# A change to a kernel

A Trainium2 kernel in raw Bass. Each change is traced through the code before it is run; then its result is given, and at the end why.

## The inputs

From the reference program:

~~~python
kernel_name = 'mk_conv_attn_hybrid_d4_conv_nchw384_r4_3f19fc'
~~~

The reference program's inputs, by name, type and shape:

~~~text
x: float32 [16, 96, 16, 16]
L0_conv_qkv_w: float32 [288, 96]
L0_conv_proj_w: float32 [96, 96]
L0_conv_proj_b: float32 [96]
L1_conv_Wq: float32 [96, 96]
L1_conv_Wk: float32 [96, 96]
L1_conv_Wv: float32 [96, 96]
L1_conv_head_w: float32 [6, 6]
L1_conv_gamma: float32 [6]
L1_conv_beta: float32 [6]
L1_conv_projW: float32 [96, 96]
L1_conv_projb: float32 [96]
L2_attn_w_attn: float32 [96, 288]
L2_attn_w_proj: float32 [96, 96]
L2_ffn_W1: float32 [384, 96]
L2_ffn_b1: float32 [384]
L2_ffn_W2: float32 [96, 384]
L2_ffn_b2: float32 [96]
L3_attn_qkv_w: float32 [288, 96]
L3_attn_qkv_b: float32 [288]
L3_attn_out_w: float32 [96, 96]
L3_attn_out_b: float32 [96]
L3_ffn_gate_w: float32 [96, 4]
L3_ffn_gate_b: float32 [4]
L3_ffn_w1: float32 [4, 96, 384]
L3_ffn_b1: float32 [4, 384]
L3_ffn_w2: float32 [4, 384, 96]
L3_ffn_b2: float32 [4, 96]
~~~

## The kernel

This version passes the check below. Parts that the changes do not touch are left out, as marked.

~~~python
import numpy as np
from contextlib import ExitStack
import concourse.bass as bass
from concourse import mybir
F32 = mybir.dt.float32
BF16 = mybir.dt.bfloat16
F32R = mybir.dt.float32r
ALU = mybir.AluOpType
ACT = mybir.ActivationFunctionType
AX = mybir.AxisListType
B, C, HH, WW = 16, 96, 16, 16
N = HH * WW
P = 128
NT = B * N // P
TPI = N // P
# ... lines 16 to 21 left out
NJ = HID // P
NG = 5
GI = B // NG
GT = GI * N
# ... lines 26 to 29 left out
START = 1
TR0 = 3
NEG = -1e30
ONE = C
# ... lines 34 to 61 left out
def hybrid_kernel(nc, x_d, w96_d, w128_d, out_d):
    ctx = ExitStack()
    with ctx:
        def sb(name, shape, dt=F32):
            return ctx.enter_context(nc.sbuf_tensor(name, shape, dt))
        sems = {}
        def sg(name):
            if name not in sems:
                sems[name] = ctx.enter_context(nc.semaphore(name))
            return sems[name]
        def own(l, what):
            return sg(f"l1_{what}" if l == 1 else f"causal_{what}")
        def upto(l, what, count):
            return own(l, what), count + (LOOP_ADDS[what] if l == 3 else 0)
        mix_d = nc.dram_tensor("l1_mix", [B, NH, N, HD], F32, kind="Internal").ap()
# ... lines 77 to 79 left out
        xc = sb("xc", [C, B * N])
        xn = sb("xn", [P, (B + 2) * N])
        tok_all = sb("tok", [P, TPI + NT, C])
        tok = tok_all[:, TPI:, :]
# ... lines 84 to 86 left out
        big = sb("big", [P, NJ * NG * GT])
# ... lines 88 to 92 left out
        chmv = sb("chmv", [P, NT, 2])
# ... lines 94 to 100 left out
        nmax = sb("nmax", [P, 2, 2, TPI])
        orec = sb("orec", [P, B + 1, TPI, NH])
        ob = sb("ob", [P, TPI, C])
# ... lines 104 to 111 stand in the diff
        ssq = sb("ssq", [P, 2, NH])
        var = sb("var", [P, 2, NH])
# ... lines 114 to 120 stand in the diff
            return w96[0:rows, a:b]
        def wb(name, rows=P):
            a, b = C128[name]
            return w128[0:rows, a:b]
        ident = wb("ident")
# ... lines 126 to 131 left out
        l0_xt = big[:, 0:NT * C].rearrange("p (t c) -> p t c", c=C)
        l0_bd = big[:, NT * C:NT * C + B * bd_w]
        l0_at = big[0:B * M, NT * C + B * bd_w:NT * C + B * bd_w + B * N]
# ... lines 135 to 140 left out
        pr2 = sb("pr2", [C, B, M, M])
        s64 = sb("s64", [C, 6, B * M])
        stft = sb("stft", [B * M, C])
# ... lines 144 to 149 stand in the diff
        NS = NE * NJ
        NB = B * N // 512
        w2hl = nc.alloc_sbuf_tensor_at("w2hl", [P, 2, NS * C], F32R, offset=big_at)
        hhl = nc.alloc_sbuf_tensor_at("hhl", [P, 4, 2, 512], F32R, offset=big_at + 2304 * 4)
        gates = big[0:C, 6400:6400 + 4096].rearrange("p (b e t) -> p b e t", b=2, e=NE)
        ytmp = big[0:C, 10496:10496 + 1024].rearrange("p (b t) -> p b t", b=2)
# ... lines 156 to 170 left out
        def _(sp):
            half = B * N // 4
            for i in range(4):
                sp.dma_start(xc[:, i * half:(i + 1) * half], x_d[:, i * half:(i + 1) * half]).then_inc(sg(f"x_loaded{i}"), 16)
            sp.dma_start(w128[:, :], w128_d).then_inc(sg("w128_loaded"), 16)
            sp.dma_start(w96[:, :], w96_d).then_inc(sg("w96_loaded"), 16)
            flat = mix_d.rearrange("i g q d -> (i g q d)").rearrange("(t p c) -> p t c", p=P, c=C)
            def stack(l, n, par):
                sp.wait_ge(*upto(l, "hi", n + 1))
                for t, (hq, hk) in enumerate(((0, 0), (0, 1), (1, 0), (1, 1))):
                    if t == 1:
                        sp.wait_ge(*upto(l, "lo", n + 1))
                    parts = hl[:, par, :, :, :].rearrange("c a h x -> c (a h) x")[:, hq:hk + 3:hk + 2 - hq, :]
                    for hh in range(2):
                        r0 = hh * 4 * HD + t * HD
# ... lines 186 to 207 stand in the diff
                for par in range(2):
                    sp.wait_ge(*upto(l, f"stacked{par}", STK * (B // 2 + 1)))
            def load_gates(t):
                sp.dma_start(gates[:, t % 2], gate_d[:, t * 512:(t + 1) * 512].unsqueeze(0).broadcast_to([C, NE, 512])).then_inc(sg(f"moe_gates{t % 2}"), 16)
            sp.wait_ge(sg("moe_gate_t"), 1)
            sp.dma_start(gate_d.rearrange("e (t k) -> (e t) k", k=P), gate_t).then_inc(sg("moe_gate_stored"), 16)
            sp.wait_ge(sg("moe_gate_stored"), 16)
            load_gates(0)
            load_gates(1)
            for t in range(NB):
                sp.wait_ge(sg("moe_sum"), NE * (t + 1))
                sp.dma_start(out_d[:, t * 512:(t + 1) * 512], xc[:, t * 512:(t + 1) * 512]).then_inc(sg("stored"), 16)
                if t + 2 < NB:
                    load_gates(t + 2)
            sp.wait_ge(sg("stored"), 16 * NB)
        @block.gpsimd
        def _(pool):
            nc.gpsimd.memset(ones[:, :], 1.0).then_inc(sg("ones_set"), 1)
            nc.gpsimd.memset(l0_bd, 0.0).then_inc(sg("bd_zeroed"), 1)
            nc.gpsimd.memset(xn[:, B * N:], 1.0).then_inc(sg("pad_set"), 1)
            pool.wait_ge(sg("pad_set"), 1)
            pool.sem_inc(sg("zeroed"), START)
            for n, t in enumerate((qh[C:P], xn[C:P, 0:B * N], xb[C:P], kh[C:P], oc[C:P], vh[:, :, :, :, :], qk[:, :, :, :, :].bitcast(F32),
                      tok_all[:, 0:TPI, :], on_all[:, 0:TPI, :])):
                pool.wait_ge(sg("zeroed"), START + n)
# ... lines 233 to 239 stand in the diff
            pool.wait_ge(sg("w128_loaded"), 16)
            nc.gpsimd.tensor_copy(identb[:, :], ident).then_inc(sg("bf_consts"), 1)
            nc.gpsimd.tensor_copy(maskb[:, :], wb("mask")).then_inc(sg("bf_consts"), 1)
            pool.wait_ge(sg("pad_set"), 1)
            def stage(l, n, par):
                pool.wait_ge(sg("pad_set"), 1)
                nc.gpsimd.tensor_copy(xb[0:C, par, :], xn[0:C, bass.ds(n * N, N)]).then_inc(own(l, "xb"), 1)
            def mix(l, n, par):
                pool.wait_ge(sg("l1_q_sb"), n + 1)
                for g in range(NH):
                    last = nc.gpsimd.tensor_tensor(qh[0:C, par, g, :], qs[:, :], wa("l1_hw", C)[:, g:g + 1].broadcast_to([C, N]), ALU.mult)
# ... lines 251 to 256 left out
            def square_sums(m):
# ... lines 258 to 264 left out
                link(nc.gpsimd.tensor_scalar(esq[:, :, :], esq[:, :, :], float(N // 2), None, ALU.mult))
                link(nc.gpsimd.tensor_tensor(esq[:, :, :], esq[:, :, :], e[:, :, :, 2], ALU.add))
                link(nc.gpsimd.tensor_tensor(esq[:, :, 0], esq[:, :, 0], esq[:, :, 1], ALU.add))
                link(nc.gpsimd.tensor_tensor(esq[:, :, 0], esq[:, :, 0], rec, ALU.mult))
                link(nc.gpsimd.tensor_tensor(esq[:, :, 0], esq[:, :, 0], rec, ALU.mult))
                nc.gpsimd.tensor_tensor(ssq[:, m % 2, :], esq[:, 0:NH, 0], esq[:, NH:, 0], ALU.add).then_inc(sg("l1_ssq"), 1)
            def scale_outputs(m):
# ... lines 272 to 274 left out
                link(nc.gpsimd.tensor_tensor(rs, rs, wb("l1_gamma"), ALU.mult))
                link(nc.gpsimd.tensor_scalar(add, rs, -1.0 / N, None, ALU.mult))
                link(nc.gpsimd.tensor_tensor(add, add, wb("l1_beta"), ALU.add))
# ... lines 278 to 290 stand in the diff
                if l == 1:
                    pool.wait_ge(sg("l0_res"), 8)
                    nc.gpsimd.memset(et[:, 3:NH], 1.0).then_inc(sg("et_set"), 1)
                for n in range(2):
                    if l != 2:
                        pool.wait_ge(sg(f"l{l}_xn"), n + 1 if l == 1 else 1)
                        stage(l, n, n)
# ... lines 298 to 301 left out
                if l == 3:
                    nc.gpsimd.tensor_copy(w2hl[:, 0, :], wb("f3_w2")).then_inc(sg("f3_w2hi"), 1)
                    pool.wait_ge(sg("f3_w2hi"), 1)
                    nc.gpsimd.tensor_tensor(w2hl[:, 1, :], wb("f3_w2"), w2hl[:, 0, :].bitcast(F32), ALU.subtract).then_inc(sg("f3_w2lo"), 1)
                if l == 1:
                    pool.wait_ge(sg("l1_v_ps"), 1)
                    stage(l, 2, 0)
                    for i in range(B):
# ... lines 310 to 337 stand in the diff
                            pool.wait_ge(*upto(l, "v_ps", i + 1))
                            stage(l, i + 2, par)
                if l == 1:
                    nc.gpsimd.tensor_copy(w1hl[:, 0, :], wa("f3_w1")).then_inc(sg("f3_whi"), 1)
                    pool.wait_ge(sg("f3_whi"), 1)
                    nc.gpsimd.tensor_tensor(w1hl[:, 1, :], wa("f3_w1"), w1hl[:, 0, :].bitcast(F32), ALU.subtract).then_inc(sg("f3_wlo"), 1)
                if l == 3:
                    pool.wait_ge(*upto(l, "et0", START + 3 * B))
                    pool.wait_ge(*upto(l, "et1", START + 3 * B))
                    pool.wait_ge(*upto(l, "added", B + 1 + START))
# ... lines 348 to 365 left out
        def _(act):
            for name in ["l1_et0", "l1_et1", "causal_et1"]:
                act.sem_inc(sg(name), START)
# ... lines 369 to 371 left out
            def norm_tail(name):
                norm_sqrt(name, P, NT)
                act.wait_ge(sg("norm_scale"), TURN[name] // 8 + 1)
                for g in range(9):
                    if g < 8:
                        t = 4 * g + 3
                        nc.scalar.activation(on[:, t, :], tok[:, t, :], ACT.Identity, bias=st[:, 6, t:t + 1],
                                             scale=st[:, 5, t:t + 1]).then_inc(sg("ln_ta"), 1)
                    if g >= 1:
                        act.wait_ge(sg("ln_t_ps"), TURN[name] + g)
                        nc.scalar.activation(xn[0:C, (g - 1) * 512:g * 512], ps[0:C, 4 + (g - 1) % 4, :], ACT.Copy).then_inc(sg("xn_copied"), 1)
            norm_sqrt("gn0", C, B)
            for g in range(8):
                act.wait_ge(sg("l0_xt_ps"), g + 1)
                nc.scalar.activation(l0_xt[:, g * 4:(g + 1) * 4, :], ps[:, 4 + g % 2, 0:4 * C].rearrange("p (t c) -> p t c", c=C),
                                     ACT.Copy).then_inc(sg("l0_xt"), 1)
            act.wait_ge(sg("l0_dve"), L0_DVE["l0_logit"])
            nc.scalar.activation(aff[:, :, :], a0[:, :, :], ACT.Exp, scale=C ** -0.5).then_inc(sg("l0_act"), 1)
            nc.scalar.activation(st[:, 5, :], st[:, 4, :], ACT.Exp, scale=-C ** -0.5).then_inc(sg("l0_act"), 1)
            act.wait_ge(sg("l0_ps"), L0_PS["l0_qkv_ps"])
            nc.scalar.activation(qkv0[:, :, :], ps[0:C, 2, 0:3 * B * M].rearrange("p (a b) -> p a b", a=3), ACT.Copy).then_inc(sg("l0_act"), 1)
            act.wait_ge(sg("l0_dve"), L0_DVE["l0_sc"])
            nc.scalar.activation(pr2[:, :, :, :], pr[:, :, :, :], ACT.Exp, scale=(C // H0) ** -0.5).then_inc(sg("l0_act"), 1)
            act.wait_ge(sg("l0_ps"), L0_PS["l0_proj_ps"])
            nc.scalar.activation(s64[:, 5, :], ps[0:C, 0, 0:B * M], ACT.Identity, bias=wa("l0_pb", C)).then_inc(sg("l0_act"), 1)
            act.wait_ge(sg("l0_ps"), L0_PS["l0_stft_ps"])
            nc.scalar.activation(stft[:, :], ps[0:B * M, 1, 0:C], ACT.Copy).then_inc(sg("l0_act"), 1)
            for g in range(8):
                act.wait_ge(sg("l0_at_ps"), g + 1)
                nc.scalar.activation(l0_at[:, g * 512:(g + 1) * 512], ps[0:B * M, 4 + g % 2, :], ACT.Copy).then_inc(sg("l0_at"), 1)
            def copy_probs(l, k, h, hh):
                w = len(blocks(l)) * P
                act.wait_ge(*upto(l, "tr", TR0 + 2 * k + hh + 1))
                nc.scalar.activation(et[:, h, 0:w], ps[:, 4 + hh, 0:w], ACT.Copy).then_inc(own(l, f"et{hh}"), 1)
# ... lines 406 to 417 left out
            def queries(l, n, par, m=0):
                act.wait_ge(*upto(l, "q_ps", n + 1))
                if l == 1:
                    if not isinstance(n, int) or n > 0:
                        act.wait_ge(sg("l1_qmix"), n)
                    nc.scalar.activation(qs[:, :], ps[0:C, 7, 0:N], ACT.Copy, scale=QS).then_inc(sg("l1_q_sb"), 1)
                    nc.scalar.activation(kh[0:C, par, :], ps[0:C, 7, N:2 * N], ACT.Copy).then_inc(sg("l1_k_sb"), 1)
                else:
                    if not isinstance(n, int) or l == 3:
                        act.wait_ge(*upto(l, f"stacked{par}", m * STK))
                    nc.scalar.activation(hl[:, par, :, 0, :], ps[0:C, 7, :].rearrange("p (a t) -> p a t", a=2), ACT.Copy).then_inc(own(l, "hi"), 1)
            def outputs_to_sbuf(l, i):
                act.wait_ge(*upto(l, "av", i + 2))
                nc.scalar.activation(ots[0:C, :, :], ps[0:C, 6, :].rearrange("p (a t) -> p a t", a=2), ACT.Copy).then_inc(own(l, "ot"), 1)
# ... lines 432 to 458 stand in the diff
                    act.wait_ge(sg("l1_var"), m + 1)
                    rs = sca[:, m % 2, 0, :]
                    nc.scalar.activation(rs, var[:, m % 2, :], ACT.Ln).then_inc(sg("l1_logs"), 1)
                    logs[0] += 1
                    act.wait_ge(sg("l1_logs"), logs[0])
                    nc.scalar.activation(rs, rs, ACT.Exp, scale=-0.5).then_inc(sg("l1_rs"), 1)
            for l in (1, 2, 3):
# ... lines 466 to 473 left out
                if l != 2:
                    queries(l, 0, 0)
                    queries(l, 1, 1)
                if l != 2:
                    exps(l, 0, 0, 0)
                def unit(j, k, i):
                    u, par = j % 3, j // 3
                    if l > 1 and u == 2:
                        outputs_by_channel(l, i - 1)
                    if l > 1 or k + 1 < 3 * B:
# ... lines 484 to 497 stand in the diff
                        copy_probs(l, k, 2 * u, 0)
                    if l == 1 or u != 0:
                        copy_probs(l, k, 2 * u + 1, 1)
                    if l == 1 and u == 1:
                        inverse_root(i)
# ... lines 503 to 509 left out
                            unit(j, it * 6 + j, it * 2 + j // 3)
                outputs_to_sbuf(l, B - 1)
# ... lines 512 to 525 stand in the diff
                        n = HID // NG
                        nc.scalar.activation(wa("f2_w1", C)[:, g * n:(g + 1) * n], wa("f2_w1", C)[:, g * n:(g + 1) * n], ACT.Sign,
                                             bias=s64[:, 1, g:g + 1]).then_inc(sg("f2_w1s"), 1)
                    for g in range(NG):
                        n = C // NG
                        v = wb("f2_w2").rearrange("p (j o) -> p j o", j=NJ)[:, :, g * n:(g + 1) * n]
                        nc.scalar.activation(v, v, ACT.Sign, bias=amax[:, 3, g:g + 1]).then_inc(sg("f2_w2s"), 1)
                    norm_tail("lnf2")
                    act.sem_inc(sg("f2_y1"), 6)
                    for step in F2_ACT:
                        g = int(step[1])
                        if step[0] == "c":
                            for b in range(2):
                                for j in range(NJ):
                                    act.wait_ge(sg("f2_y1_ps"), g * 6 + (b * NJ + j + 1))
                                    nc.scalar.activation(y1[:, j, g * GT + b * (GT // 2):g * GT + (b + 1) * (GT // 2)], ps[:, b * NJ + j, 0:GT // 2],
                                                         ACT.Copy).then_inc(sg("f2_y1"), 1)
# ... lines 543 to 545 left out
            for g in range(8):
                act.wait_ge(sg("xres_ps"), g + 1)
                nc.scalar.activation(xc[:, g * 512:(g + 1) * 512], ps[0:C, g % 4, :], ACT.Copy).then_inc(sg("xres"), 1)
            norm_tail("lnf3")
            def split_high(t):
                if t >= 2:
                    act.wait_ge(sg("moe_h_ps"), NS * (t - 1))
                nc.scalar.activation(xhl[:, t % 2, 0, :], xn[:, t * 512:(t + 1) * 512], ACT.Copy).then_inc(sg("moe_xhi"), 1)
# ... lines 554 to 559 left out
            nc.scalar.activation(gate[:, 1, :, :], gate[:, 0, :, :], ACT.Exp).then_inc(sg("f3_gexp"), 1)
# ... lines 561 to 571 left out
        def _(pe):
            for name in ["l1_tr", "causal_tr"]:
                pe.sem_inc(sg(name), TR0)
            mm = nc.tensor.matmul
            def group_sums(name):
                pe.wait_ge(sg("gn_mv"), NORM[name])
                mm(ps[0:C, 0, 0:B], wb("avg3", C), chmv[0:C, 0:B, 0], start=True, stop=True).then_inc(sg("gn_mg"), 1)
                pe.wait_ge(sg("gn_e"), NORM[name])
                mm(ps[0:C, 0, B:2 * B], wb("avg3", C), st[0:C, 1, 0:B], start=True, stop=True).then_inc(sg("gn_vg"), 1)
# ... lines 581 to 601 left out
                    last = nc.tensor.transpose(ps[:, 4 + g % 2, t * C:(t + 1) * C], xn[0:C, a:a + P], wb("ident", C)[:, 0:C])
# ... lines 603 to 625 left out
            mm(ps[0:C, 0, 0:B * M], wa("l0_p", C), s64[:, 4, :], start=True, stop=True).then_inc(sg("l0_ps"), 1)
            pe.wait_ge(sg("l0_act"), L0_ACT["l0_stf2"])
            nc.tensor.transpose(ps[0:B * M, 1, 0:C], s64[:, 5, :], wb("ident", C)[:, 0:C]).then_inc(sg("l0_ps"), 1)
# ... lines 629 to 636 left out
            for g in range(8):
# ... lines 638 to 640 left out
                mm(ps[0:C, 2 + g % 2, :], stft[:, :], l0_at[:, g * 512:(g + 1) * 512], start=True, stop=True).then_inc(sg("l0_out_ps"), 1)
# ... lines 642 to 660 left out
            def project_qk(l, n, par):
                pe.wait_ge(*upto(l, "xb", n + 1))
                if not isinstance(n, int) or n >= 2:
                    pe.wait_ge(*upto(l, "v_sb", n - 1))
                    parts_ready(l, n - 1)
                mm(ps[0:C, 7, 0:N], wa(f"l{l}_q"), xb[:, par, :], start=True, stop=True)
                mm(ps[0:C, 7, N:2 * N], wa(f"l{l}_k"), xb[:, par, :], start=True, stop=True).then_inc(own(l, "q_ps"), 1)
            def parts_ready(l, n):
                for what in ("q_sb", "k_sb") if l == 1 else ("hi", "lo"):
                    if l == 1:
                        pe.wait_ge(sg(f"l1_{what}"), n + 1)
                    else:
                        pe.wait_ge(*upto(l, what, n + 1))
            def project_v(l, n, par):
                for t in range(TPI):
                    last = mm(ps[:, 7, t * C:(t + 1) * C], xb[:, par, t * P:(t + 1) * P], wa(f"l{l}_v"), start=True, stop=True)
                last.then_inc(own(l, "v_ps"), 1)
# ... lines 678 to 682 left out
                        last = nc.tensor.transpose(ps[:, 6, a:a + C], ots[0:C, g, q * P:(q + 1) * P], wb("ident", C)[:, 0:C])
# ... lines 684 to 694 left out
            def weigh_values(l, par, g):
                for tc in range(TPI):
                    q0 = 0 if l == 1 or tc == 0 else P
                    for r in range(3):
                        last = mm(ps[32 * r:32 * (r + 1), 6, g * N + q0:(g + 1) * N], vh[:, par, tc, 3 * g + r, :],
# ... lines 700 to 707 left out
            def output_sums(m, copied):
                if 0 <= m < B:
                    pe.wait_ge(sg("l1_ot"), copied)
                    pe.wait_ge(sg("l1_ssq"), m + 1)
# ... lines 712 to 754 stand in the diff
                    pe.wait_ge(sg("l0_res"), 8)
                if l == 3:
# ... lines 757 to 763 left out
                if l != 2:
                    mm(ps[0:C, 6, :], ident[:, 0:C], xn[:, B * N:(B + 2) * N], start=True, stop=True)
                    project_qk(l, 0, 0)
# ... lines 767 to 773 left out
                def unit(j, k, i):
# ... lines 775 to 780 left out
                    if u == 0:
                        for hh in range(2):
                            pe.wait_ge(*upto(l, f"et{hh}", START + k))
                        weigh_values(l, npar, 1).then_inc(own(l, "av"), 1)
                    if l > 1 and u == 0:
                        pe.wait_ge(sg("causal_added"), i + (LOOP_ADDS["added"] if l == 3 else 0) + START)
                        project_qk(l, i + 2, par)
                    for hh in range(2):
# ... lines 789 to 792 left out
                        pe.wait_ge(*upto(l, f"et{hh}", START + k))
                        for b, (qc, tc) in enumerate(blocks(l)):
                            last = nc.tensor.transpose(ps[:, 4 + hh, b * P:(b + 1) * P], ee[:, u, hh, qc, tc * P:(tc + 1) * P], ident)
# ... lines 796 to 806 stand in the diff
                        if l == 1:
                            output_sums(i - 2, i + 1)
# ... lines 809 to 828 stand in the diff
                        else:
                            pe.wait_ge(*upto(l, "oc", i + 1))
# ... lines 831 to 840 left out
                for hh in range(2):
                    pe.wait_ge(*upto(l, f"et{hh}", START + 3 * B))
                weigh_values(l, (B - 1) % 2, 1).then_inc(own(l, "av"), 1)
                if l == 1:
                    output_sums(B - 2, B + 1)
                outputs(l, B - 1)
# ... lines 847 to 871 stand in the diff
                    project_outputs(l, B - 1)
                if l > 1:
# ... lines 874 to 876 left out
                    parts_ready(l, B + 1)
                    pe.wait_ge(*upto(l, "added", B + 1 + START))
                if l == 2:
                    pe.wait_ge(sg("f2_wsum"), 2)
                    mm(ps[0:C, 0, 0:NG], ones[0:C, 0:C], s64[:, 0, 0:NG], start=True, stop=True)
                    mm(ps[:, 1, 0:NG], ones[:, :], amax[:, 2, :], start=True, stop=True).then_inc(sg("f2_wtot"), 1)
# ... lines 883 to 948 left out
            nc.tensor.transpose(ps[:, 0, P:2 * P], gate[:, 0, :, :].rearrange("p t e -> p (t e)"), ident).then_inc(sg("moe_gate_ps"), 1)
# ... lines 950 to 956 left out
        def _(dve):
            dve.sem_inc(sg("causal_et0"), START)
            dve.sem_inc(sg("causal_added"), START)
# ... lines 960 to 989 left out
            def token_stats(tiles):
                for t in tiles:
                    last = V.bn_stats(chst[:, t, :], tok[:, t, :])
                link(last)
                for t in tiles:
                    last = V.bn_aggr(chmv[:, t, :], chst[:, t, :])
                return last
# ... lines 997 to 1014 left out
            V.tensor_scalar(stf[:, :], stf[:, :], 1.0 / (SB * SB), None, ALU.mult).then_inc(sg("l0_dve"), 1)
# ... lines 1016 to 1019 left out
            V.tensor_tensor(a0[:, :, :], lg, last_dim(st[:, 4, :], M), ALU.subtract).then_inc(sg("l0_dve"), 1)
# ... lines 1021 to 1024 left out
            V.tensor_tensor(aff[:, :, :], aff[:, :, :], last_dim(st[:, 7, :], M), ALU.mult).then_inc(sg("l0_dve"), 1)
# ... lines 1026 to 1034 left out
            V.tensor_tensor(s64[:, 2, :], ps[0:C, 3, 0:B * M], s64[:, 1, :], ALU.mult).then_inc(sg("l0_dve"), 1)
            dve.wait_ge(sg("l0_act"), L0_ACT["l0_qkv"])
            q0, k0, v0 = (qkv0[:, a, :].rearrange("p (i m) -> p i m", m=M) for a in range(3))
            V.tensor_tensor(pr[:, :, :, :], last_dim(q0, M), mid_dim(k0, 2, M), ALU.mult).then_inc(sg("l0_dve"), 1)
# ... lines 1039 to 1043 left out
            V.tensor_tensor(pr_f, sc, last_dim(s64[:, 3, :], M), ALU.subtract).then_inc(sg("l0_dve"), 1)
# ... lines 1045 to 1050 left out
            for g in range(8):
                dve.wait_ge(sg("l0_out_ps"), g + 1)
                V.tensor_tensor(xc[:, g * 512:(g + 1) * 512], ps[0:C, 2 + g % 2, :], xc[:, g * 512:(g + 1) * 512], ALU.add).then_inc(sg("l0_res"), 1)
# ... lines 1054 to 1064 left out
            def keys(l, n, par, m=0):
                if l > 1:
                    dve.wait_ge(*upto(l, "hi", n + 1))
                    if not isinstance(n, int) or l == 3:
                        dve.wait_ge(*upto(l, f"stacked{par}", m * STK))
                    V.tensor_tensor(hl[:, par, :, 1, :], ps[0:C, 7, :].rearrange("p (a t) -> p a t", a=2), hl[:, par, :, 0, :].bitcast(F32), ALU.subtract).then_inc(own(l, "lo"), 1)
            def values(l, n, par):
                dve.wait_ge(*upto(l, "v_ps", n + 1))
                if not isinstance(n, int) or n > 0:
                    dve.wait_ge(*upto(l, "av", n))
                src = ps[:, 7, 0:TPI * C].rearrange("p (t h d) -> p t h d", t=TPI, d=HD)
                V.tensor_copy(vh[:, par, :, :, 0:HD], src).then_inc(own(l, "v_sb"), 1)
            def normalise_outputs(l, i):
# ... lines 1078 to 1083 left out
                for q in range(TPI):
# ... lines 1085 to 1088 left out
                    last = V.tensor_tensor(dst.rearrange("p (h d) -> p h d", d=HD), src[:, q, :, 0:HD], last_dim(rec[:, q, :], HD), ALU.mult)
                last.then_inc(own(l, "on" if l > 1 else "added"), 1)
            def add_outputs(l, i):
                dve.wait_ge(*upto(l, "out_ps", i + 2))
                tv = tok_all[:, bass.ds(i * TPI + TPI, TPI), :]
                V.tensor_tensor(tv, ps[:, 7, 0:TPI * C].rearrange("p (t c) -> p t c", c=C), tv, ALU.add).then_inc(own(l, "added"), 1)
            def variance(m):
                if 0 <= m < B:
                    dve.wait_ge(sg("l1_ssq_ps"), m + 1)
                    if m >= 2:
                        dve.wait_ge(sg("l1_out"), m - 1)
# ... lines 1100 to 1115 stand in the diff
                    dve.wait_ge(sg("l1_xn"), B)
                    link(V.tensor_tensor(st[0:C, 7, 0:B], chmv[0:C, 0:B, 0], st[0:C, 5, 0:B], ALU.mult))
                    link(V.tensor_tensor(st[0:C, 7, 0:B], st[0:C, 7, 0:B], st[0:C, 6, 0:B], ALU.add))
                    link(V.tensor_scalar(st[0:C, 7, 0:B], st[0:C, 7, 0:B], float(N), None, ALU.mult))
# ... lines 1120 to 1122 left out
                if l != 2:
                    w = 2 if l == 1 else 3
                    V.tensor_scalar(wa(f"l{w}_q"), wa(f"l{w}_q"), QS, None, ALU.mult).then_inc(sg(f"l{w}_wq"), 1)
                    keys(l, 0, 0)
                    values(l, 0, 0)
# ... lines 1128 to 1130 left out
                def unit(j, k, i):
# ... lines 1132 to 1141 left out
                    if l > 1 and u == 0:
                        copy_probs(0)
                        keys(l, i + 2, par, it + 1)
                        copy_probs(1)
                    if l > 1 and u == 1:
                        values(l, i + 1, npar)
# ... lines 1148 to 1150 left out
                    if l == 1:
                        dve.wait_ge(sg("l1_exp"), 2 * k + 2)
                        if u == 0 and i >= 2:
                            dve.wait_ge(sg("l1_ssq"), i - 1)
                        for hh in range(2):
# ... lines 1156 to 1174 stand in the diff
                            unit(i % 2 * 3 + u, 3 * i + u, i)
                else:
# ... lines 1177 to 1179 left out
                normalise_outputs(l, B - 1)
                if l > 1:
# ... lines 1182 to 1196 stand in the diff
                    w2v = wb("f2_w2").rearrange("p (j o) -> p j o", j=NJ)
                    for j in range(NJ):
# ... lines 1199 to 1202 left out
                    V.tensor_scalar(s64[:, 1, 0:NG], ps[0:C, 0, 0:NG], -1.0 / (n1 * C), None, ALU.mult)
                    V.tensor_scalar(amax[:, 3, :], ps[:, 1, 0:NG], -1.0 / (n2 * HID), None, ALU.mult).then_inc(sg("f2_z"), 1)
                    V.memset(wa("f2_w1", C)[:, NG * n1:HID], 0.0).then_inc(sg("f2_w1z"), 1)
# ... lines 1206 to 1213 left out
                    for step in F2_DVE:
# ... lines 1215 to 1224 left out
                        elif what == "y":
                            if g == 0:
                                dve.wait_ge(sg("f2_w2s"), NG)
                            for b in range(2):
                                dve.wait_ge(sg("f2_y2_ps"), 2 * g + b + 1)
                                t0 = g * 6 + b * 3
                                V.tensor_tensor(y2[:, t0:t0 + 3, :], ps[:, 6 + b, 0:3 * C].rearrange("p (t c) -> p t c", c=C),
                                                mid_dim(wb("f2_b2"), 1, 3), ALU.add).then_inc(sg("f2_y2"), 1)
# ... lines 1233 to 1242 left out
            for t in range(2):
                dve.wait_ge(sg("moe_xhi"), t + 1)
                V.tensor_tensor(xhl[:, t, 1, :], xn[:, t * 512:(t + 1) * 512], xhl[:, t, 0, :].bitcast(F32), ALU.subtract).then_inc(sg("moe_x"), 1)
# ... lines 1246 to 1249 left out
            V.tensor_tensor(gl, gp, last_dim(st[:, 0, :], NE), ALU.subtract).then_inc(sg("f3_gl"), 1)
# ... lines 1251 to 1276 left out
            V.tensor_tensor(by_expert, ge, last_dim(st[:, 1, :], NE), ALU.mult).then_inc(sg("f3_gate"), 1)
            def split_low(t):
                dve.wait_ge(sg("moe_xhi"), t + 1)
                V.tensor_tensor(xhl[:, t % 2, 1, :], xn[:, t * 512:(t + 1) * 512], xhl[:, t % 2, 0, :].bitcast(F32), ALU.subtract).then_inc(sg("moe_x"), 1)
# ... lines 1281 to 1355 left out
~~~

## The check

Each version is built for the chip and then run in the instruction-level simulator with its race detector on. The run must end, and the outputs must be finite and agree with the reference within bounds. A version can fail by a data race, a semaphore race, a deadlock, NaN or inf, wrong values, a read of memory that it has not written, or a refusal by the build. The simulator fills memory that was never written with NaN and refuses most reads of bytes that still belong to an earlier tile.

## Change 1, to the kernel above

~~~diff
--- before.py
+++ after.py
@@ -104,8 +104,7 @@
         oc = sb("oc", [P, N])
         ee = sb("ee", [P, 3, 2, TPI, N])
         ots = sb("ots", [P, 2, N])
-        mixin = sb("mixin", [P, 2, TPI, C])
-        mixt = sb("mixt", [P, N])
+        onn = sb("onn", [P, 2, 4, C])
         w1hl = sb("w1hl", [P, 2, NE * HID], F32R)
         est = sb("est", [P, 2, TPI, NH, 6])
         esq = sb("esq", [P, TPI * NH, 2])
@@ -114,7 +113,7 @@
         eps = sb("eps", [P, 1])
         vsum = sb("vsum", [P, 2, C])
         sca = sb("sca", [P, 2, 2, NH])
-        lnr = sb("lnr", [P, TPI])
+        lnr = sb("lnr", [P, 2, 4])
         ps = ctx.enter_context(nc.psum_tensor("ps", [P, 8, 512], F32))
         def wa(name, rows=P):
             a, b = C96[name]
@@ -144,6 +143,7 @@
         xsr = big[0:C, 2048:2048 + B * P].rearrange("p (i r) -> p i r", r=P)
         et = big[:, 4096:4096 + NH * 2 * N].rearrange("p (h x) -> p h x", h=NH)
         xt = big[:, 4096:4096 + NT * C].rearrange("p (t c) -> p t c", c=C)
+        mixt = big[:, 10240:10240 + 1024].rearrange("p (a t) -> p a t", a=2)
         qh = big[:, 7168:7168 + 2 * NH * N].rearrange("p (a h t) -> p a h t", a=2, h=NH)
         y1 = big[:, :].rearrange("p (j t) -> p j t", j=NJ)
         y2 = on
@@ -186,22 +186,18 @@
                         sp.dma_start(qk[r0:r0 + HD, par, :, :, :].bitcast(F32),
                                      parts[hh * (C // 2):(hh + 1) * (C // 2)].bitcast(F32)).then_inc(own(l, f"stacked{par}"), 16)
             for m in range(B):
-                if m >= B - 4 and m < B - 2:
-                    stack(2, m - (B - 4), m % 2)
                 sp.wait_ge(sg("l1_out"), m + 1)
                 for q in range(TPI):
                     sp.dma_start(mix_d[m, :, q * P:(q + 1) * P, :].rearrange("g q d -> q g d"),
                                  on1[:, q, m + 1, :].rearrange("p (g d) -> p g d", d=HD)).then_inc(sg("l1_stored"), 16)
                 sp.wait_ge(sg("l1_stored"), 16 * TPI * (m + 1))
-                if m >= 2:
-                    sp.wait_ge(sg("l1_mt_ps"), m - 1)
-                sp.dma_start(mixin[:, m % 2, :, :], flat[:, m * TPI:(m + 1) * TPI, :]).then_inc(sg(f"l1_mixed{m % 2}"), 16)
-            for par in range(2):
-                sp.wait_ge(sg(f"l1_mixed{par}"), 16 * (B // 2))
+                sp.dma_start(tok[:, m * TPI:(m + 1) * TPI, :], flat[:, m * TPI:(m + 1) * TPI, :]).then_inc(sg(f"l1_mixed{m % 2}"), 16)
             for l in (2, 3):
-                if l == 3:
-                    stack(l, 0, 0)
-                    stack(l, 1, 1)
+                stack(l, 0, 0)
+                stack(l, 1, 1)
+                if l == 2:
+                    for par in range(2):
+                        sp.wait_ge(sg(f"l1_mixed{par}"), 16 * (B // 2))
                 with sp.Fori(0, B // 2) as it:
                     for par in range(2):
                         stack(l, it * 2 + (par + 2), par)
@@ -233,7 +229,7 @@
                 nc.gpsimd.memset(t, 0.0).then_inc(sg("zeroed"), 1)
             pool.wait_ge(sg("zeroed"), START + 9)
             for n, t in enumerate((xn[ONE:ONE + 1, :], xb[ONE:ONE + 1, :, :], oc[ONE:ONE + 1, :], vh[:, :, :, :, HD:HD + 1],
-                                   mixt[C:P, :])):
+                                   mixt[C:P, :, :])):
                 nc.gpsimd.memset(t, 1.0).then_inc(sg("ones_rows"), 1)
                 pool.wait_ge(sg("ones_rows"), n + 1)
             nc.gpsimd.memset(eps[:, :], 1e-5).then_inc(sg("eps_set"), 1)
@@ -278,13 +274,13 @@
                 nc.gpsimd.tensor_tensor(o, o, mid_dim(last_dim(rs, HD), 1, TPI), ALU.mult)
                 link(nc.gpsimd.tensor_tensor(vo, vo, last_dim(add, HD), ALU.mult))
                 nc.gpsimd.tensor_tensor(o, o, mid_dim(vo, 1, TPI), ALU.add).then_inc(sg("l1_out"), 1)
-            def normed_tokens(m):
-                pool.wait_ge(sg("l1_scale"), m + 1)
-                if m >= 1:
-                    pool.wait_ge(sg("l1_t_ps"), m)
-                for t in range(TPI):
-                    last = nc.gpsimd.tensor_scalar(ob[:, t, :], tok[:, m * TPI + t, :], chmv[:, m * TPI + t, 0:1], lnr[:, t:t + 1],
-                                                   ALU.subtract, ALU.mult)
+            def normed_tokens(g):
+                pool.wait_ge(sg("l1_scale"), g + 1)
+                if g >= 2:
+                    pool.wait_ge(sg("l1_t_ps"), g - 1)
+                for t in range(2, 4):
+                    a = g * 4 + t
+                    last = nc.gpsimd.tensor_scalar(onn[:, g % 2, t, :], tok[:, a, :], chmv[:, a, 0:1], lnr[:, g % 2, t:t + 1], ALU.subtract, ALU.mult)
                 last.then_inc(sg("l1_normed"), 1)
             for l in (1, 2, 3):
                 pool.wait_ge(sg("w96_loaded"), 16)
@@ -310,28 +306,26 @@
                         pool.wait_ge(sg("l1_s_ps"), i * 3 + 3)
                         if i + 2 < B:
                             mix(l, i + 2, i % 2)
-                        if i >= 4:
-                            normed_tokens(i - 4)
                         if i < B - 1:
                             pool.wait_ge(sg("l1_v_ps"), i + 2)
                             if i + 3 < B:
                                 stage(l, i + 3, (i + 1) % 2)
-                            else:
-                                pool.wait_ge(sg("l2_xn"), i + 4 - B)
-                                stage(2, i + 3 - B, (i + 1) % 2)
                         if i >= 2:
                             scale_outputs(i - 2)
                         if i >= 1:
                             square_sums(i - 1)
                     square_sums(B - 1)
                     scale_outputs(B - 2)
-                    normed_tokens(B - 4)
                     scale_outputs(B - 1)
-                    for m in range(B - 3, B):
-                        normed_tokens(m)
+                    for g in range(8):
+                        normed_tokens(g)
+                        if g < 2:
+                            pool.wait_ge(sg("l2_xn"), 1)
+                            pool.wait_ge(sg("l1_v_ps"), B)
+                            stage(2, g, g)
                 else:
                     if l == 2:
-                        pool.wait_ge(sg("l2_xn"), B)
+                        pool.wait_ge(sg("l2_xn"), 8)
                     with pool.Fori(0, B // 2) as it:
                         for par in range(2):
                             i = it * 2 + par
@@ -432,27 +426,29 @@
             def outputs_by_channel(l, i):
                 act.wait_ge(*upto(l, "oc_ps", i + 2))
                 nc.scalar.activation(oc[0:C, :], ps[0:C, 6, 0:N], ACT.Copy).then_inc(own(l, "oc"), 1)
-            def mixed_tokens(i):
-                m = i - 4
-                if 0 <= m < B:
-                    act.wait_ge(sg("l1_y_ps"), m + 1)
-                    nc.scalar.activation(tok[:, m * TPI:(m + 1) * TPI, :], ps[:, 7, 0:TPI * C].rearrange("p (t c) -> p t c", c=C),
-                                         ACT.Copy).then_inc(sg("l1_tok"), 1)
-                m = i - 5
-                if 0 <= m < B:
-                    act.wait_ge(sg("l1_t_ps"), m + 1)
-                    nc.scalar.activation(xn[0:C, m * N:(m + 1) * N], ps[0:C, 7, TPI * C:TPI * C + N], ACT.Copy).then_inc(sg("l2_xn"), 1)
             logs = [0]
-            def inverse_deviation(i):
-                m = i - 4
-                if 0 <= m < B:
-                    act.wait_ge(sg("l1_stats"), m + 1)
-                    if m >= 1:
-                        act.wait_ge(sg("l1_normed"), m)
-                    nc.scalar.activation(lnr[:, :], chmv[:, m * TPI:(m + 1) * TPI, 1], ACT.Ln, bias=eps[:, :]).then_inc(sg("l1_logs"), 1)
-                    logs[0] += 1
-                    act.wait_ge(sg("l1_logs"), logs[0])
-                    nc.scalar.activation(lnr[:, :], lnr[:, :], ACT.Exp, scale=-0.5).then_inc(sg("l1_scale"), 1)
+            def mixed_copy(g):
+                act.wait_ge(sg("l1_mt_ps"), g + 1)
+                if g >= 2:
+                    act.wait_ge(sg("l1_y_ps"), g - 1)
+                nc.scalar.activation(mixt[0:C, g % 2, :], ps[0:C, 4 + g % 2, :], ACT.Copy).then_inc(sg("l1_mt"), 1)
+            def mixed_tokens(g):
+                act.wait_ge(sg("l1_y_ps"), g + 1)
+                nc.scalar.activation(tok[:, g * 4:(g + 1) * 4, :], ps[:, 2 + g % 2, 0:4 * C].rearrange("p (t c) -> p t c", c=C),
+                                     ACT.Copy).then_inc(sg("l1_tok"), 1)
+            def inverse_deviation(g):
+                act.wait_ge(sg("l1_stats"), g + 1)
+                if g >= 2:
+                    act.wait_ge(sg("l1_normed"), g - 1)
+                    act.wait_ge(sg("l1_normed_v"), g - 1)
+                r = lnr[:, g % 2, :]
+                nc.scalar.activation(r, chmv[:, g * 4:(g + 1) * 4, 1], ACT.Ln, bias=eps[:, :]).then_inc(sg("l1_logs"), 1)
+                logs[0] += 1
+                act.wait_ge(sg("l1_logs"), logs[0])
+                nc.scalar.activation(r, r, ACT.Exp, scale=-0.5).then_inc(sg("l1_scale"), 1)
+            def normed_channels(g):
+                act.wait_ge(sg("l1_t_ps"), g + 1)
+                nc.scalar.activation(xn[0:C, g * 512:(g + 1) * 512], ps[0:C, g % 2, :], ACT.Copy).then_inc(sg("l2_xn"), 1)
             def inverse_root(i):
                 m = i - 2
                 if 0 <= m < B:
@@ -484,14 +480,9 @@
                         exps(l, k + 1, (j + 1) % 2, (u + 1) % 3)
                     if u == 0:
                         outputs_to_sbuf(l, i - 1)
-                    if l == 1 and u == 0:
-                        mixed_tokens(i)
                     if l == 1 and u == 1:
                         if i + 2 < B:
                             queries(l, i + 2, par)
-                        else:
-                            queries(2, i + 2 - B, par)
-                        inverse_deviation(i)
                     if l > 1 and u == 0:
                         queries(l, i + 2, par, (k - j) // 6 + 1 if isinstance(k, int) else it + 1)
                     if l == 1 or u == 1:
@@ -512,14 +503,21 @@
                 if l > 1:
                     outputs_by_channel(l, B - 1)
                 if l == 1:
-                    mixed_tokens(B)
                     inverse_root(B)
-                    inverse_deviation(B)
+                    for g in range(11):
+                        if g < 8:
+                            mixed_copy(g)
+                        if 1 <= g < 9:
+                            mixed_tokens(g - 1)
+                        if g == 2:
+                            inverse_root(B + 1)
+                        if 2 <= g < 10:
+                            inverse_deviation(g - 2)
+                        if g >= 3:
+                            normed_channels(g - 3)
+                        if g in (5, 7):
+                            queries(2, (g - 5) // 2, (g - 5) // 2)
                     exps(2, 0, 0, 0)
-                    inverse_root(B + 1)
-                    for i in range(B + 1, B + 5):
-                        mixed_tokens(i)
-                        inverse_deviation(i)
                 if l == 2:
                     act.wait_ge(sg("f2_z"), 1)
                     for g in range(NG):
@@ -712,43 +710,32 @@
                     pe.wait_ge(sg("l1_xsum"), 1)
                     mm(ps[:, 6, 4 * C:5 * C], xsr[:, m, :], wa("l1_v", C), start=True, stop=True)
                     mm(ps[:, 6, 5 * C:5 * C + NH], ones[:, :], ssq[:, m % 2, :], start=True, stop=True).then_inc(sg("l1_ssq_ps"), 1)
-            def mixed_to_channels(m):
-                if 0 <= m < B:
-                    pe.wait_ge(sg(f"l1_mixed{m % 2}"), 16 * (m // 2 + 1))
-                    for t in range(TPI):
-                        last = nc.tensor.transpose(ps[0:C, 7, TPI * C + t * P:TPI * C + (t + 1) * P], mixin[:, m % 2, t, :], ident)
-                    last.then_inc(sg("l1_mt_ps"), 1)
-            def project_mixed(m):
-                if 0 <= m < B:
-                    pe.wait_ge(sg("l1_mt"), m + 1)
-                    pe.wait_ge(sg("l1_v_sb"), min(m + 5, B))
-                    for t in range(TPI):
-                        a = (m * TPI + t) * P
-                        mm(ps[:, 7, t * C:(t + 1) * C], mixt[0:ONE + 1, t * P:(t + 1) * P], wa("l1_p", ONE + 1), start=True, stop=False)
-                        last = mm(ps[:, 7, t * C:(t + 1) * C], xc[:, a:a + P], wb("ident", C)[:, 0:C], start=False, stop=True)
-                    last.then_inc(sg("l1_y_ps"), 1)
-            def normed_back(m):
-                if 0 <= m < B:
-                    pe.wait_ge(sg("l1_normed"), m + 1)
-                    pe.wait_ge(sg("l1_v_sb"), min(m + 6, B))
-                    if m + 1 < B:
-                        pe.wait_ge(sg("l1_mt"), m + 2)
-                    for t in range(TPI):
-                        last = nc.tensor.transpose(ps[0:C, 7, TPI * C + t * P:TPI * C + (t + 1) * P], ob[:, t, :], ident)
-                    last.then_inc(sg("l1_t_ps"), 1)
-            def first_qk(n):
-                pe.wait_ge(sg("l2_wq"), 1)
-                pe.wait_ge(sg("l1_v_sb"), B - 1 + n)
-                if n == 0:
-                    parts_ready(1, B - 1)
-                else:
-                    parts_ready(2, 0)
-                project_qk(2, n, n)
-            def bank_read(i):
-                if i >= 4:
-                    pe.wait_ge(sg("l1_tok"), i - 3)
-                if i >= 5:
-                    pe.wait_ge(sg("l2_xn"), i - 4)
+            def mixed_to_channels(g):
+                for par in range(2):
+                    pe.wait_ge(sg(f"l1_mixed{par}"), 16 * (g + 1))
+                if g >= 2:
+                    pe.wait_ge(sg("l1_mt"), g - 1)
+                for t in range(4):
+                    last = nc.tensor.transpose(ps[0:C, 4 + g % 2, t * P:(t + 1) * P], tok[:, g * 4 + t, :], ident)
+                last.then_inc(sg("l1_mt_ps"), 1)
+            def project_mixed(g):
+                pe.wait_ge(sg("l1_mt"), g + 1)
+                if g >= 2:
+                    pe.wait_ge(sg("l1_tok"), g - 1)
+                for t in range(4):
+                    a = (g * 4 + t) * P
+                    y = ps[:, 2 + g % 2, t * C:(t + 1) * C]
+                    mm(y, mixt[0:ONE + 1, g % 2, t * P:(t + 1) * P], wa("l1_p", ONE + 1), start=True, stop=False)
+                    last = mm(y, xc[:, a:a + P], wb("ident", C)[:, 0:C], start=False, stop=True)
+                last.then_inc(sg("l1_y_ps"), 1)
+            def normed_back(g):
+                pe.wait_ge(sg("l1_normed"), g + 1)
+                pe.wait_ge(sg("l1_normed_v"), g + 1)
+                if g >= 2:
+                    pe.wait_ge(sg("l2_xn"), g - 1)
+                for t in range(4):
+                    last = nc.tensor.transpose(ps[0:C, g % 2, t * P:(t + 1) * P], onn[:, g % 2, t, :], ident)
+                last.then_inc(sg("l1_t_ps"), 1)
             for l in (1, 2, 3):
                 if l == 1:
                     group_sums("gn1")
@@ -796,11 +783,8 @@
                         last.then_inc(own(l, "tr"), 1)
                     if u == 0:
                         if l == 1:
-                            bank_read(i)
                             if i + 2 < B:
                                 project_qk(l, i + 2, par)
-                            else:
-                                first_qk(i + 2 - B)
                         else:
                             outputs(l, i - 1)
                     if u == 1:
@@ -809,20 +793,12 @@
                             outputs(l, i - 1)
                         if l > 1 or i + 2 < B:
                             parts_ready(l, i + 2)
-                        else:
-                            parts_ready(2, i + 2 - B)
-                        if l == 1:
-                            mixed_to_channels(i - 3)
                         if l > 1 or i + 1 < B:
                             project_v(l, i + 1, npar)
-                        else:
-                            project_v(2, 0, 0)
                         if l > 1:
                             outputs_back(l, i - 1)
                     if u == 2:
                         if l == 1:
-                            normed_back(i - 4)
-                            project_mixed(i - 3)
                             pe.wait_ge(*upto(l, "added", i + 1))
                             if i >= 2:
                                 pe.wait_ge(sg("l1_var"), i - 1)
@@ -847,25 +823,35 @@
                 if l == 1:
                     pe.wait_ge(sg("l1_exp"), 6 * B)
                     pe.wait_ge(sg("l1_max"), 3 * B)
+                    for g in range(11):
+                        if g < 8:
+                            mixed_to_channels(g)
+                        if g == 2:
+                            pe.wait_ge(sg("l1_added"), B + 1)
+                            pe.wait_ge(sg("l1_var"), B - 1)
+                            output_sums(B - 1, B + 1)
+                        if 1 <= g < 9:
+                            project_mixed(g - 1)
+                        if g >= 3:
+                            normed_back(g - 3)
+                        if g == 5:
+                            pe.wait_ge(sg("l2_wq"), 1)
+                            parts_ready(1, B - 1)
+                            pe.wait_ge(sg("l1_v_sb"), B)
+                            project_qk(2, 0, 0)
+                        if g == 6:
+                            parts_ready(2, 0)
+                            project_v(2, 0, 0)
+                        if g == 7:
+                            pe.wait_ge(sg("causal_v_sb"), 1)
+                            project_qk(2, 1, 1)
+                    pe.wait_ge(sg("l1_var"), B)
+                    mm(ps[0:C, 6, :], ident[:, 0:C], xn[:, B * N:(B + 2) * N], start=True, stop=True)
+                    pe.wait_ge(sg("l2_xn"), 8)
                     keys_ready(2, 0, 0, 0)
                     score_unit(2, 0, 0, 0, 0)
                     score_unit(2, 0, 1, 1, 1)
-                    pe.wait_ge(sg("causal_v_sb"), 1)
-                    bank_read(B)
-                    mixed_to_channels(B - 3)
-                    normed_back(B - 4)
-                    project_mixed(B - 3)
-                    pe.wait_ge(sg("l1_added"), B + 1)
-                    pe.wait_ge(sg("l1_var"), B - 1)
-                    output_sums(B - 1, B + 1)
-                    for i in range(B + 1, B + 4):
-                        bank_read(i)
-                        mixed_to_channels(i - 3)
-                        normed_back(i - 4)
-                        project_mixed(i - 3)
-                    pe.wait_ge(sg("l1_var"), B)
-                    mm(ps[0:C, 6, :], ident[:, 0:C], xn[:, B * N:(B + 2) * N], start=True, stop=True)
-                    pe.wait_ge(sg("l2_xn"), B)
+                    pe.wait_ge(sg("l2_xn"), 8)
                 if l > 1:
                     outputs_back(l, B - 1)
                     pe.wait_ge(*upto(l, "v_sb", B + 1))
@@ -1100,16 +1086,17 @@
                     V.tensor_copy(vsum[:, m % 2, :], ps[:, 6, 4 * C:5 * C])
                     V.tensor_scalar(var[:, m % 2, :], ps[:, 6, 5 * C:5 * C + NH], 1.0 / (N * N), 1e-5 - 1.0 / (N * N),
                                     ALU.mult, ALU.add).then_inc(sg("l1_var"), 1)
-            def mixed_copy(m):
-                if 0 <= m < B:
-                    dve.wait_ge(sg("l1_mt_ps"), m + 1)
-                    if m >= 1:
-                        dve.wait_ge(sg("l1_y_ps"), m)
-                    V.tensor_copy(mixt[0:C, :], ps[0:C, 7, TPI * C:TPI * C + N]).then_inc(sg("l1_mt"), 1)
-            def mixed_stats(m):
-                if 0 <= m < B:
-                    dve.wait_ge(sg("l1_tok"), m + 1)
-                    token_stats(range(m * TPI, (m + 1) * TPI)).then_inc(sg("l1_stats"), 1)
+            def mixed_stats(g):
+                dve.wait_ge(sg("l1_tok"), g + 1)
+                token_stats(range(g * 4, g * 4 + 4)).then_inc(sg("l1_stats"), 1)
+            def normed_tokens(g):
+                dve.wait_ge(sg("l1_scale"), g + 1)
+                if g >= 2:
+                    dve.wait_ge(sg("l1_t_ps"), g - 1)
+                for t in range(2):
+                    a = g * 4 + t
+                    last = V.tensor_scalar(onn[:, g % 2, t, :], tok[:, a, :], chmv[:, a, 0:1], lnr[:, g % 2, t:t + 1], ALU.subtract, ALU.mult)
+                last.then_inc(sg("l1_normed_v"), 1)
             for l in (1, 2, 3):
                 if l == 1:
                     group_norm("gn1")
@@ -1156,19 +1143,11 @@
                             for q in range(TPI):
                                 last = V.bn_stats(est[:, par, q, 2 * u + hh, :], ee[:, u, hh, q, :])
                         last.then_inc(sg("l1_est"), 1)
-                        if u == 0:
-                            mixed_stats(i - 4)
                     if l == 1 and u == 1:
                         normalise_outputs(l, i - 1)
                         variance(i - 2)
-                        if i + 2 >= B:
-                            keys(2, i + 2 - B, par)
                         if i + 1 < B:
                             values(l, i + 1, npar)
-                        else:
-                            dve.wait_ge(sg("l1_av"), B)
-                            values(2, 0, 0)
-                        mixed_copy(i - 3)
                 if l == 1:
                     for i in range(B):
                         for u in range(3):
@@ -1182,15 +1161,19 @@
                     add_outputs(l, B - 1)
                 if l == 1:
                     variance(B - 2)
-                    mixed_copy(B - 3)
-                    mixed_stats(B - 4)
+                    for g in range(10):
+                        if 1 <= g < 9:
+                            mixed_stats(g - 1)
+                        if g == 2:
+                            variance(B - 1)
+                        if g >= 2:
+                            normed_tokens(g - 2)
+                        if g in (5, 7):
+                            keys(2, (g - 5) // 2, (g - 5) // 2)
+                        if g == 6:
+                            values(2, 0, 0)
                     maxima(2, 0, 0)
                     maxima(2, 1, 1)
-                    variance(B - 1)
-                    for i in range(B + 1, B + 4):
-                        mixed_copy(i - 3)
-                        mixed_stats(i - 4)
-                dve.wait_ge(*upto(l, "added", B + 1 + (0 if l == 1 else START)))
                 if l == 2:
                     n1, n2 = HID // NG, C // NG
                     V.tensor_reduce(out=s64[:, 0, 0:NG], in_=wa("f2_w1", C)[:, 0:NG * n1].rearrange("p (g o) -> p g o", g=NG), axis=AX.X, op=ALU.add).then_inc(sg("f2_wsum"), 1)
~~~

### Trace

1. Hunks in order.
 - Buffers: `mixin` and `mixt` go, `onn [P,2,4,C]` arrives, `lnr` becomes `[P,2,4]`, and `mixt` becomes a view of `big` at 10240..11264.
 - SP: the mixed reads go into `tok` instead of `mixin`; the waits on `l1_mt_ps` go; `stack(2,..)` moves after the m loop, and the total wait on `l1_mixed` moves behind both stacks.
 - Pool: `mixt[C:P,:,:]` is memset; `normed_tokens(g)` does t=2,3 of groups of 4 tiles; layer-2 staging moves to the tail.
 - ACT: `mixed_copy`, `mixed_tokens`, `inverse_deviation`, `normed_channels` and `queries(2,..)` run in an 11-trip tail on banks 4/5, 2/3, 0/1 and 7.
 - PE: the matching transposes and matmuls move to the tail, with `output_sums(B-1)` at g=2.
 - DVE: `mixed_stats`, `normed_tokens` (t=0,1), `keys` and `values` move to the tail; the wait on `added` after the loop goes.

2. Space. Removed: `mixin` 2·2·96·4 = 1536 B, `mixt` 1024 B, `lnr` 8 B. Added: `onn` 3072 B, `lnr` 32 B. Growth is 536 B; the total cannot be formed from the printed lines.

3. Does the `mixt` view collide? `qh` starts at 7168, and `mixt` starts at 10240. With NH 6, inferred from C=96 and 16-wide heads, `qh` spans 3072 words and stops exactly there. `et` and `xt` lie lower. The upper rows get 1.0 from Pool, and rows 0..95 are written by `mixed_copy` before `mt` rises, so `mixt[0:ONE+1, ...]` is fully written. `y1` and `ytmp` overwrite these words only in later layers. The width of `l0_bd` is left out, but `l0_at` occupies rows 0:B*M only, and ACT's copies come after its own layer 0. No collision shows.

4. SP loop, by hand. At m=0: wait `l1_out`≥1, two stores, wait `l1_stored`≥32, then the read into `tok[:, 0:2, :]` with `.then_inc(sg(f"l1_mixed{m % 2}"), 16)`, on `l1_mixed0`. At m=1: the same with `l1_stored`≥64, the read on `l1_mixed1`. At m=2: `l1_out`≥3, stores, `l1_stored`≥96, then a read into `tok[:, 4:6, :]` on `l1_mixed0` again. The DRAM read-after-write is covered, as the store counts are full totals.

5. Is the m=0 read known to be complete when the m=2 read is issued? Formerly `if m >= 2: sp.wait_ge(sg("l1_mt_ps"), m - 1)` ensured it: PE had waited for the first read in full and transposed it. That wait is deleted, because the destination is no longer double-buffered. What remains on SP is `l1_out` and `l1_stored`. For m=2, `l1_out`≥3 comes from Pool's `scale_outputs`, whose printed lines and chain (`l1_rs`, `l1_var`, `l1_ssq_ps`) consume no mixed read. `l1_stored` counts only the stores. SP's only wait on `l1_mixed` is the total `16 * (B // 2)`, after all reads and both stacks.

6. Does any consumer wait at an intermediate count? In the PE tail:
 `for par in range(2): pe.wait_ge(sg(f"l1_mixed{par}"), 16 * (g + 1))`.
 At g=0 PE wants `l1_mixed0`≥16 and `l1_mixed1`≥16, meaning m=0 and m=1. By then the reads of m=2, 4, ... may be issued, each adding 16 to the same semaphore. At g=3 the wait is 64 of a final 128. Only g=7, at 128, needs every increment.

7. Could same-queue order rescue it? The Trainium skill says of DMA that completion is not FIFO per issuing engine, and that two DMAs in flight sharing one semaphore let "sem ≥ 16·(k+1)" pass before DMA k has landed, because later engine completions fill the count. That is this pattern: 16 can consist of increments from m=0 and m=2 mixed. Splitting by parity keeps only neighbours apart, not m from m+2. So the wait at g=0 can be met by different increments, and the transpose of `tok[:, 0, :]` may read bytes still being written. This is a semaphore race, with a data race on `tok` behind it. The time between reads makes it unlikely to bite in values, but nothing orders them.

8. Do the other shared DMA semaphores show the same? `stacked{par}` is reused only after `hi`, whose ACT writer waited for the previous stack. `moe_gates` is reloaded only after `moe_sum`. `stored` is awaited at its total. `l1_mixed` alone has lost its ordering.

9. Deadlock in the tail? At g=2 PE passes `mixed_to_channels(2)` (needs `l1_mt`≥1, from ACT g=0), then `output_sums(15)`, then `project_mixed(1)`. ACT g=2 does `mixed_copy(2)`, `mixed_tokens(1)`, then `inverse_root(B + 1)`, which needs `l1_var` 16. DVE g=2 does `mixed_stats(1)` and then `variance(15)`, fed by PE's sums. Pool then finishes `scale_outputs(15)` and starts `normed_tokens(0)`, with `l1_scale`≥1 from ACT's `inverse_deviation(0)`. PE g=3 `normed_back(0)` has both halves. At g=5 PE `project_qk(2,0,0)` has `xb` from Pool after `l2_xn`≥1; ACT `queries` and DVE `keys` follow; g=6 `parts_ready(2,0)` and `values`; g=7 `causal_v_sb`≥1. The final trip g=10 does only `normed_back(7)` and `normed_channels(7)`. SP is free of the m loop once `l1_out` reaches 16, so it never blocks g=7. No cycle.

10. Banks. 4/5 are reused after `l1_mt` g-1, 2/3 after `l1_tok` g-1, 0/1 after `l2_xn` g-1. Before the tail PE has waited `et0`, `et1`, `l1_exp` and `l1_max`. Bank 7 for `project_qk(2,0,0)` waits `l1_v_sb` B. `onn` is rewritten after `l1_t_ps` g-1; `lnr` after both `normed` counts. These close.

11. The removed DVE wait on `added`: for l=2 PE still waits `added` before the matmul raising `f2_wtot`; the DVE lines that would wait for it are left out, so this stays open and carries no weight.

12. Weighing. Legality, banks and progress hold on the printed lines. The reuse of `l1_mixed0` and `l1_mixed1` with several reads outstanding exists on every schedule, since no edge orders m before m+2, and PE's wait at g=0 meets it first. The forecast is a semaphore race; a report as a data race on `tok` is the lesser alternative.

Verdict before the run: it fails with a semaphore race (chance of passing: 10 in 100).

### Result

The version failed with a data race.

~~~text
RaceCondition: Single-core race (core 0)
READ(tok) without proper synchronization with prior op WRITE(tok) which is DVE instruction #1329, but this READ is only synchronized with DVE instructions through #1328.
Prior Instruction I-8406 : DVE TensorTensor wait:S[causal_out_ps]>=34 out=[dt.float32@tok_set+3072:[[3264, 128], [1, 192]]] in=[dt.float32@ps_set+3584:[[4096, 128], [1, 192]], dt.float32@tok_set+3072:[[3264, 128], [1, 192]]] op=AluOpType.add  update:S[causal_added]++1
Current Instruction I-8437 : DVE BNStats out=[dt.float32@chst_set+180:[[192, 128], [1, 6]]] in=[dt.float32@tok_set+3072:[[3264, 128], [1, 96]]] 
~~~

## Trying a fix

The message names two DVE instructions. I-8406 is `add_outputs`: it waits `causal_out_ps` at 34, adds into `tok_set+3072` and raises `causal_added`. At 96 words a tile, 3072 is tile 32 of `tok_all`, hence image 15 (15·2+2). Layer 2 would wait 15+2 = 17 there, so 34 is layer 3, with a likely loop addition of 17. I-8437 is a `BNStats` of `token_stats` reading that tile into `chst_set+180`, tile 30 at 6 words each. DVE is synchronised only through #1328, the write being #1329. The change deleted `dve.wait_ge(*upto(l, "added", B + 1 + (0 if l == 1 else START)))`. Step 11 left this open, looking only at layer 2, where `f2_wtot` likely orders DVE. A repair must make DVE wait for its last add; the old place serves every layer.

~~~diff
--- before.py
+++ after.py
@@ -1175,4 +1175,5 @@
                     maxima(2, 0, 0)
                     maxima(2, 1, 1)
+                dve.wait_ge(*upto(l, "added", B + 1 + (0 if l == 1 else START)))
                 if l == 2:
                     n1, n2 = HID // NG, C // NG
~~~

The restored wait needs all B+1 `added` increments, the last from I-8406, so the layer 3 statistics start after that write. DVE raises every one itself before the wait, so no cycle arises, and the new tail of layer 1 is untouched. No space changes. The run had already passed the `l1_mixed` waits and layer 2. A semaphore report on `l1_mixed` or a fault in the remaining layer 3 code is the residual risk. Chance of passing: 90 in 100.

The patched version passed the check.

The pass confirms that the missing wait on `added` was the only fault the check met; the patched version was not run on a chip. The wait cures the layer 3 fault and keeps the rest of the change. In layer 1 it adds no order: PE waits for `l1_added` at B + 1 before the sums that DVE's `variance(B - 1)` waits for. That `f2_wtot` orders DVE in layer 2, and the loop addition of 17, were guesses at left-out lines.

## Why change 1 failed

The rule that decides the case is that a read after a write on the Vector engine needs a semaphore wait or an explicit drain; the message applies it, and the Trainium skill's VectorE page states that the DRAIN after every operation does not make such a read safe. Before the change, the deleted line gave that wait at the end of every layer. In layer 3 no printed line stands in for it.

For a chip, the same page reports stale reads between consecutive operations, gone with one intervening DVE operation. Statistics of earlier tiles likely run between the two, but their call is not printed, so harm on a chip is unclear.

The trace in hindsight. Step 11 met the place and dropped it: "for l=2 PE still waits `added`" and "carries no weight". It never asked about layer 3, where `token_stats` opens with reads of `tok` and no wait of its own.

Steps 7 and 12 forecast a semaphore race on `l1_mixed`. Step 5 is right that `l1_stored` counts only the stores, but the steps built on it miss that a full count of later stores also covers an earlier read; step 12's "no edge orders m before m+2" is false for that reason. Step 8's "`l1_mixed` alone has lost its ordering" falls with them. The patched version keeps those lines and passes. Step 6 is right that PE waits at intermediate counts.

Step 7's "nothing orders them" is also wrong by the skill's DMA page: a semaphore increment lands after every earlier write from its SDMA engine, across queues. The stores and the mixed reads both have 128 as the slowest dimension, hence 16 engines. The full `l1_stored` wait at m=1 therefore follows the m=0 read and its increments. Step 7 cited the shared-semaphore warning without weighing these full waits in between.

To carry over. When a change deletes a wait that stands in a loop over layers, check each layer's last write against its next read, even on the same Vector engine. Before calling a shared DMA semaphore racy, check which full waits on later DMAs of the same queue that run on the same SDMA engines lie between.
